# A change to a kernel

A Trainium2 kernel in raw Bass. Each change is traced through the code before it is run; then its result is given, and at the end why.

## The kernel

This version passes the check below. Parts that the changes do not touch are left out, as marked.

~~~python
from contextlib import ExitStack
import numpy as np
import concourse.bass as bass
from concourse import mybir
F32 = mybir.dt.float32
BF16 = mybir.dt.bfloat16
F32R = mybir.dt.float32r
ALU = mybir.AluOpType
ACT = mybir.ActivationFunctionType
AX = mybir.AxisListType
B, S, D = 4, 1024, 128
NH, DK = 16, 8
HQ = 4
NG = NH // HQ
NQ = B * NG
T = 128
TB = S // T
NT = B * TB
CH = 512
NP = 3
KR = NP * NP * DK
KM = KR + NP
VW = 32
NE, NI = 7, 352
EX = NE + 1
IC = [(0, 128), (128, 128), (256, 96)]
EPS = 1e-5
SCALE = float(DK) ** -0.5
LOW = -3.0e38
CG = CH // T
STEPS = [(c, k, max(0, k - CG * c) * T) for c in range(S // CH) for k in range(CG * (c + 1))]
NS = len(STEPS)
PIECES = []
for _h in range(HQ):
# ... lines 35 to 41 left out
NM = len(PIECES)
EARLY = NM // HQ
SLOTS = 3
STEP_COST, PIECE_COST = 60, 120
SHIFT_SLOT = (NS - 3) * SLOTS
RING = 3
# ... lines 48 to 52 left out
    slots, total = [], 0
    for s, (_, _, q0) in enumerate(STEPS):
# ... lines 55 to 57 left out
    scale = total / sum(PIECE_COST + x[3] for x in PIECES)
    plan, at = [], 0
    for kind, off, p in pieces + late:
        slot = next((s for end, s in slots if at < end), NS * SLOTS - 1)
# ... lines 62 to 71 left out
        out += [x for x in plan if x[0] == s]
    return out
def adaln_block(nc, x_d, wq_d, wk_d, wv_d, wo_d, sw_g_d, sw_u_d, sw_d_d, wr_d, rb_d, c_d, wmod_d,
                cos_d, sin_d, eye_d, tri_d, out_d):
    KPART = [0, 1, 2, 0, 1]
    qs_d = nc.dram_tensor("q_parts_scratch", [NQ, NP, DK * HQ, S], BF16, kind="Internal").ap()
    ks_d = nc.dram_tensor("k_parts_scratch", [NQ, len(KPART), DK * HQ, S], BF16, kind="Internal").ap()
    ctx = ExitStack()
    with ctx:
        def sb(name, shape, dt=F32, at=None):
            return (at or ctx).enter_context(nc.sbuf_tensor(name, shape, dt))
        def sem(name):
            return ctx.enter_context(nc.semaphore(name))
        xs = sb("xs", [T, NT, D])
        eye = sb("eye", [128, 128])
        wo = sb("wo", [D, D])
        gate_a = sb("gate_a", [128, B, D])
        gate_b = sb("gate_b", [128, B, D])
        mod1 = sb("mod1", [D, 2, B])
        mod2 = sb("mod2", [D, 2, B])
        xn = sb("xn", [T, NT, D])
        o_all = xn[:].rearrange("p t d -> p (t d)").rearrange("p (n k e) -> p n k e", n=NQ, k=TB)
# ... lines 94 to 98 left out
        rb = sb("rb", [128, NE])
        wr = sb("wr", [D, NE])
# ... lines 101 to 106 left out
        tri = sb("tri", [T, CH], at=att)
# ... lines 108 to 115 left out
        wq = sb("wq", [D, 2, D], at=pre)
        wk = sb("wk", [D, 2, D], at=pre)
        wv = sb("wv", [D, D], at=pre)
# ... lines 119 to 121 left out
        wmod = sb("wmod", [D, 6, D], at=pre)
        mag = sb("mag", [128, 2, B * D], at=pre)
        cos = sb("cos", [128, S], at=pre)
        sin = sb("sin", [128, S], at=pre)
# ... lines 126 to 130 left out
        moe = ctx
        h2_hi = sb("h2_hi", [D, NT * T], F32R, at=moe)
        h2_lo = sb("h2_lo", [D, NT * T], F32R, at=moe)
        w_raw = sb("w_raw", [D, 2, 2, NI], at=moe)
        w_hi = sb("w_hi", [D, EX, 2, NI], F32R, at=moe)
        w_lo = sb("w_lo", [D, EX, 2, NI], F32R, at=moe)
        wd = sb("wd", [128, EX, len(IC), D], at=moe)
        o_tile = sb("o_tile", [T, NT, D], at=moe)
        oT = sb("oT", [D, 2, CH], at=moe)
        att_o = sb("att_o", [T, 2, CH], at=moe)
        logit = sb("logit", [T, NT, NE], at=moe)
        prob = sb("prob", [T, NT, NE], at=moe)
        rank = sb("rank", [T, NT, NE], at=moe)
        beats = sb("beats", [T, NT, NE], at=moe)
        rsum = sb("rsum", [T, NT], at=moe)
        route = sb("route", [T, NT, NE], at=moe)
        sg = sb("sg", [128, 3, CH], at=moe)
        hid = sb("hid", [128, 2, len(IC), CH], at=moe)
        acc = sb("acc", [T, 2, CG, D], at=moe)
        ps = ctx.enter_context(nc.psum_tensor("ps", [128, 8, CH], F32))
        s_in0 = sem("s_in0")
        s_in = sem("s_in")
        s_x = [sem(f"s_x_row{b}") for b in range(B)]
        s_link = sem("s_link")
# ... lines 155 to 161 left out
        s_seen_act, s_seen_pool, s_seen_dve = sem("s_seen_act"), sem("s_seen_pool"), sem("s_seen_dve")
# ... lines 163 to 200 left out
        s_lg_free = sem("s_lg_free")
# ... lines 202 to 206 left out
        s_wlo = sem("s_wlo")
        s_wd = sem("s_wd")
        s_gu = sem("s_gu")
        s_silu = sem("s_silu")
        s_hid = sem("s_hid")
        s_dn = sem("s_dn")
        s_dn_free = sem("s_dn_free")
        s_res = sem("s_res")
        s_out = sem("s_out")
        block = ctx.enter_context(nc.Block())
        def quad(i, r):
            return 3 * i + r
        def third(i, r):
            return i + r // 3
        FULL = ring_plan(True, True, True)
        FIRST = ring_plan(False, True, True)
        PRE = [("max", 0, p) for p in range(NM)] + [("shift", 0, None)] + [("max", 1, p) for p in range(EARLY)]
# ... lines 224 to 226 left out
        RL = len(FULL)
# ... lines 228 to 249 left out
                    body(i, r)
            for r in (1, 2, 3):
                body(4, r)
        @block.sync
        def _(sp):
            for dst, src in ((c_t[:], c_d), (wmod[:], wmod_d.rearrange("k (j f) -> k j f", j=6)),
                             (eye[:], eye_d)):
                sp.dma_start(dst, src).then_inc(s_in0, 16)
            xv = x_d.rearrange("(t p) d -> p t d", p=T)
            for b in range(B):
                sp.dma_start(xs[:, b * TB:(b + 1) * TB, :], xv[:, b * TB:(b + 1) * TB, :]).then_inc(s_x[b], 16)
            for dst, src in ((wq[:], wq_d.rearrange("j k m -> k j m")), (wk[:], wk_d.rearrange("j k m -> k j m")),
                             (wv[:], wv_d), (cos[:], cos_d), (sin[:], sin_d), (wo[:], wo_d), (tri[:], tri_d),
                             (wr[:], wr_d), (rb[:], rb_d[0:1, :].to_broadcast((128, NE)))):
                sp.dma_start(dst, src).then_inc(s_in, 16)
            with sp.Fori(0, B) as b:
                for u in range(2):
                    for w, (scr, kept) in enumerate(((qs_d, range(NP)), (ks_d, KPART))):
                        sp.wait_ge(s_parts, (b * 2 + u) * 2 + w + 1)
                        for slot, p in enumerate(kept):
                            dst = scr[bass.ds(b * NG, NG), slot, :, u * CH:(u + 1) * CH]
# ... lines 271 to 285 left out
            for u in range(2):
                sp.wait_ge(s_spill[u], B * 16 * (NP + len(KPART)) + 16)
            sp.wait_ge(s_fill, 1)
            for r in range(2):
                load_quad(0, r)
            load_shift(0, 0)
            def body(i, r):
                n = quad(i, r)
                if not (isinstance(i, int) and n + 2 >= NQ):
                    if not (isinstance(i, int) and n == 0):
                        sp.wait_ge(s_scores, n * (2 * NS))
                    load_quad(i, r + 2)
                if not (isinstance(i, int) and n + 1 >= NQ):
                    load_shift(i, r + 1)
            quads(sp, body)
            sp.wait_ge(s_ring_free, ring_base(0, NQ) + 1)
            for c, (i0, w) in enumerate(IC):
                sp.dma_start(wd[0:w, :, c, :], sw_d_d[:, i0:i0 + w, :].rearrange("e p h -> p e h")).then_inc(s_wd, 16)
            for e in range(EX):
                if e >= 2:
                    sp.wait_ge(s_wlo, e - 1)
                sp.dma_start(w_raw[:, e % 2, 0, :], sw_g_d[e, :, :]).then_inc(s_wraw[e % 2], 16)
                sp.dma_start(w_raw[:, e % 2, 1, :], sw_u_d[e, :, :]).then_inc(s_wraw[e % 2], 16)
            ov = out_d.rearrange("(t p) d -> p t d", p=T)
            with sp.Fori(0, B) as b:
                for u in range(2):
                    sp.wait_ge(s_res, b * 2 + u + 1)
                    sp.dma_start(ov[:, bass.ds(b * TB + u * CG, CG), :],
                                 xs[:, bass.ds(b * TB + u * CG, CG), :]).then_inc(s_out, 16)
            sp.wait_ge(s_out, 16 * 2 * B)
        @block.gpsimd
        def _(pool):
            for m in range(3):
                nc.gpsimd.memset(ka[m][64:KM, :], 1.0)
# ... lines 320 to 335 left out
            def body(i, r):
                n = quad(i, r)
                if not (isinstance(i, int) and n + 1 >= NQ):
                    if not (isinstance(i, int) and n == 0):
                        pool.wait_ge(s_pv, n * NS - (NS - 1))
                    values(i, r + 1)
                for s, (c, k, q0) in enumerate(STEPS):
                    if k < CG * c:
                        continue
                    pool.wait_ge(s_exp, n * (2 * NS) + 2 * (s + 1))
                    pool.sem_inc(s_seen_pool, 1)
                    p = probs[s % 4][:, :, 0:T]
                    nc.gpsimd.affine_select(out=p, in_=p, compare_op=ALU.is_ge, fill=0.0, base=0,
                                            pattern=[[0, HQ], [1, T]], channel_multiplier=-1).then_inc(s_mask, 1)
            quads(pool, body)
            for e in range(EX):
                pool.wait_ge(s_whi, e + 1)
                nc.gpsimd.tensor_tensor(w_lo[:, e, :, :], w_raw[:, e % 2, :, :], w_hi[:, e, :, :].bitcast(F32),
                                        ALU.subtract).then_inc(s_wlo, 1)
        @block.scalar
        def _(act):
            act.wait_ge(s_in0, 48)
            nc.scalar.activation(c_s[:], c_t[:], ACT.Silu).then_inc(s_csilu, 1)
            act.wait_ge(s_var, 1)
            nc.scalar.activation(rstd[:], rstd[:], ACT.Sqrt).then_inc(s_std, 1)
            act.wait_ge(s_mod, 1)
# ... lines 362 to 391 left out
            def body(i, r):
                n = quad(i, r)
                first = isinstance(i, int) and n == 0
                for s, (c, k, q0) in enumerate(STEPS):
                    if not (first and s < 4):
                        act.wait_ge(s_pv, n * NS + s - 3)
                    for h in range(2):
                        act.wait_ge(s_scores, n * (2 * NS) + 2 * s + h + 1)
                        nc.scalar.activation(probs[s % 4][:, 2 * h:2 * h + 2, 0:CH - q0], ps[:, 2 * h:2 * h + 2, q0:CH],
                                             ACT.Exp, scale=SCALE).then_inc(s_exp, 1)
                    if s == 1 and not first:
                        copy_out(i, r - 1, 1, None)
                    if s == 5:
                        copy_out(i, r, 0, None)
# ... lines 406 to 428 left out
            for e in range(EX // 2, EX):
                first_part(e)
            act.wait_ge(s_max7, 1)
            nc.scalar.activation(prob[:], logit[:], ACT.Exp).then_inc(s_exp7, 1)
            with act.Fori(0, B) as b:
                for u in range(2):
                    for e in range(EX):
                        for c, (i0, w) in enumerate(IC):
                            g = (b * 2 + u) * (EX * len(IC)) + e * len(IC) + c
                            act.wait_ge(s_gu, g + 1)
                            act.wait_ge(s_hid, g + 1)
                            nc.scalar.activation(sg[0:w, c, :], ps[0:w, 2 * c, :], ACT.Silu).then_inc(s_silu, 1)
        @block.vector
        def _(dve):
            chain = [0]
            def link(ins):
                chain[0] += 1
                ins.then_inc(s_link, 1)
                dve.wait_ge(s_link, chain[0])
            V = nc.vector
# ... lines 449 to 451 left out
            dve.sem_inc(s_gated, 2)
            dve.sem_inc(s_lg_free, 2)
            dve.sem_inc(s_hid, len(IC))
            dve.sem_inc(s_dn_free, 2)
            for u in range(2):
                dve.sem_inc(s_spill[u], 16)
            def tile_stats(t0, count):
                for j in range(count):
                    V.bn_stats(stats[:, bass.ds(t0 + j, 1), :].rearrange("p o s -> p (o s)"),
                               xs[:, bass.ds(t0 + j, 1), :].rearrange("p o s -> p (o s)"))
# ... lines 462 to 498 left out
                link(V.tensor_tensor(mag[:, 1, :], ps[:, bank, :], mag[:, 1, :], ALU.max))
                link(V.scalar_tensor_tensor(g[:].rearrange("p b d -> p (b d)"), mag[:, 0, :], -1.0, mag[:, 1, :],
                                            ALU.add, ALU.mult))
            dve.sem_inc(s_mod, 1)
            dve.wait_ge(s_in, 16 * 9)
            with dve.Fori(0, B) as b:
                for u in range(2):
                    n = b * 2 + u
                    dve.wait_ge(s_spill[u], b * (16 * (NP + len(KPART))) + 16)
                    part = [[qk_parts[:, u, w, p, :] for p in range(NP)] for w in range(2)]
                    ra = [rot[:, u, w, 0, :] for w in range(2)]
# ... lines 510 to 540 left out
            AUX = 7
# ... lines 542 to 612 left out
            def body(i, r):
                n = quad(i, r)
                plan = plan_of(i, r)
                lk = [0]
                first = isinstance(i, int) and n == 0
                lbase = l0 if first else n * AUX + (l0 - 2)
                rbase = ring_base(i, r)
                for k, (s, kind, off, what) in enumerate(plan):
                    if k and kind == "norm" and plan[k - 1][1] == "norm":
                        dve.wait_ge(s_ring_free, rbase + k)
                    dve.wait_ge(s_ring, rbase + (k + 1))
                    ring_item(i, r, k, kind, off, what, (lbase, lk))
                    if kind == "max" and what == NM - 1:
                        dve.wait_ge(s_ring_free, rbase + (k + 1))
                        full_max((r + off) % 3)
# ... lines 628 to 635 left out
            def tile_pair(b, u):
                return b * TB + u * CG
# ... lines 638 to 685 left out
                    V.tensor_tensor(beats[:, :, j + 1:NE], pj.to_broadcast((T, NT, NE - 1 - j)), prob[:, :, j + 1:NE], ALU.is_ge)
                link(V.memset(beats[:, :, j:j + 1], 0.0))
                link(V.tensor_tensor(rank[:], rank[:], beats[:], ALU.add))
            link(V.tensor_scalar(rank[:], rank[:], 1.5, None, ALU.is_lt))
            link(V.tensor_tensor(prob[:], prob[:], rank[:], ALU.mult))
            link(V.reduce_sum(rsum[:], prob[:], AX.X))
            link(V.reciprocal(rsum[:], rsum[:]))
            link(V.tensor_tensor(route[:], prob[:], rsum[:].unsqueeze(2).to_broadcast((T, NT, NE)), ALU.mult))
            base4 = chain[0]
            def gather(b, u, e):
                d = (b * 2 + u) * EX + e
                dve.wait_ge(s_dn, d + 1)
                src = ps[:, 6 + e % 2, :].rearrange("p (j d) -> p j d", j=CG)
                if e == 0:
                    V.tensor_copy(acc[:, u, :, :], src).then_inc(s_dn_free, 1)
                else:
                    dve.wait_ge(s_dn_free, d + 2)
                    for j in range(CG):
                        w = route[:, bass.ds(b * TB + (u * CG + j), 1), e - 1]
                        last = V.scalar_tensor_tensor(acc[:, u, j, :], src[:, j, :], w, acc[:, u, j, :],
                                                      ALU.mult, ALU.add)
                    last.then_inc(s_dn_free, 1)
            def finish(b, u):
                n = b * 2 + u
                dve.wait_ge(s_dn_free, (n + 1) * EX + 2)
                V.tensor_tensor(acc[:, u, :, :], acc[:, u, :, :], gate_b[:, bass.ds(b, 1), :].to_broadcast((T, CG, D)),
                                ALU.mult).then_inc(s_link, 1)
                dve.wait_ge(s_link, n + (base4 + 1))
                xt = xs[:, bass.ds(tile_pair(b, u), CG), :]
                V.tensor_tensor(xt, xt, acc[:, u, :, :], ALU.add).then_inc(s_res, 1)
            with dve.Fori(0, B) as b:
                for u in range(2):
                    for e in range(EX):
                        for c, (i0, w) in enumerate(IC):
                            g = (b * 2 + u) * (EX * len(IC)) + e * len(IC) + c
                            dve.wait_ge(s_silu, g + 1)
                            V.tensor_tensor(hid[0:w, e % 2, c, :], sg[0:w, c, :], ps[0:w, 2 * c + 1, :],
                                            ALU.mult).then_inc(s_hid, 1)
                        if e:
                            gather(b, u, e - 1)
                    gather(b, u, EX - 1)
                    finish(b, u)
        @block.tensor
        def _(pe):
            MM = nc.tensor.matmul
            pe.wait_ge(s_in0, 48)
            pe.wait_ge(s_csilu, 1)
            for k, j in enumerate((0, 1, 3, 4)):
                MM(ps[:, 0, k * B:(k + 1) * B], wmod[:, j, :], c_s[:], start=True, stop=True)
            pe.wait_ge(s_cb, 1)
            for bank, j in ((1, 2), (2, 5)):
                for b in range(B):
                    last = MM(ps[:, bank, b * D:(b + 1) * D], c_b[:, b, :], wmod[:, j, :], start=True, stop=True)
            last.then_inc(s_modps, 1)
            pe.wait_ge(s_mod, 1)
            pe.wait_ge(s_in, 16 * 9)
            for b in range(B):
                for u in range(2):
                    n = b * 2 + u
# ... lines 745 to 863 left out
                    for j in range(CG):
                        last = MM(ps[:, 6 + u, j * NE:(j + 1) * NE], hT[:, u, j * T:(j + 1) * T], wr[:], start=True, stop=True)
                    last.then_inc(s_lg, 1)
            pe.wait_ge(s_lg_free, 2 + 2 * B)
            pe.wait_ge(s_split2, 2 * B)
            pe.wait_ge(s_wlo, EX)
            pe.wait_ge(s_wd, 16 * len(IC))
            def down(b, u, e):
                d = (b * 2 + u) * EX + e
                pe.wait_ge(s_hid, (d + 2) * len(IC))
                pe.wait_ge(s_dn_free, d + 1)
                for j in range(CG):
                    for c, (i0, w) in enumerate(IC):
                        last = MM(ps[:, 6 + e % 2, j * D:(j + 1) * D], hid[0:w, e % 2, c, j * T:(j + 1) * T],
                                  wd[0:w, e, c, :], start=(c == 0), stop=(c == len(IC) - 1))
                last.then_inc(s_dn, 1)
            with pe.Fori(0, B) as b:
                for u in range(2):
                    cols = bass.ds((b * 2 + u) * CH, CH)
                    for e in range(EX):
                        d = (b * 2 + u) * EX + e
                        for c, (i0, w) in enumerate(IC):
                            pe.wait_ge(s_hid, d * len(IC) + c + 1)
                            for g in range(2):
                                trio = ((w_hi, h2_hi), (w_lo, h2_hi), (w_hi, h2_lo))
                                for k, (wt, ht) in enumerate(trio):
                                    last = MM(ps[0:w, 2 * c + g, :], wt[:, e, g, i0:i0 + w], ht[:, cols],
                                              start=(k == 0), stop=(k == 2))
                            last.then_inc(s_gu, 1)
                        if e:
                            down(b, u, e - 1)
                    down(b, u, EX - 1)
_INS = ["x", "wq", "wk", "wv", "wo", "gate", "up", "down", "wr", "rb", "c", "wmod", "cos", "sin", "eye", "tri"]
def kernel(L0_attn_x, L0_attn_W_q, L0_attn_W_k, L0_attn_W_v, L0_attn_W_o, L0_ffn_sg, L0_ffn_su, L0_ffn_sd,
           L0_ffn_rg, L0_ffn_ru, L0_ffn_rd, L0_ffn_wr, L0_ffn_rb, L0_c, L0_wmod):
    import concourse.bacc as bacc
    from concourse.bass_utils import run_bass_kernel_spmd
    def rows(w, swap):
        w = np.asarray(w).reshape(NG, HQ, DK, D)
        if swap:
            w = w[:, :, [d ^ 1 for d in range(DK)], :]
        return w.transpose(0, 2, 1, 3).reshape(D, D).T
    def both(w):
        return np.stack([rows(w, False), rows(w, True)])
# ... lines 908 to 910 left out
    cos = np.cos(ang)[:, dim // 2].T
    sin = np.sin(ang)[:, dim // 2].T * np.where(dim % 2 == 0, -1.0, 1.0)[:, None]
    tri = np.zeros((T, CH), np.float32)
    tri[:, CH - T:] = np.where(np.arange(T)[None, :] > np.arange(T)[:, None], LOW, 0.0)
    def experts(shared, routed):
        return np.concatenate([np.asarray(shared)[None], np.asarray(routed)])
    vals = [
        np.asarray(L0_attn_x).reshape(B * S, D), both(L0_attn_W_q), both(L0_attn_W_k),
        np.asarray(L0_attn_W_v).T, np.asarray(L0_attn_W_o).T,
        experts(L0_ffn_sg, L0_ffn_rg).transpose(0, 2, 1), experts(L0_ffn_su, L0_ffn_ru).transpose(0, 2, 1),
        experts(L0_ffn_sd, L0_ffn_rd).transpose(0, 2, 1), np.asarray(L0_ffn_wr).T,
        np.asarray(L0_ffn_rb).reshape(1, NE), np.asarray(L0_c).T, np.asarray(L0_wmod),
        cos.astype(np.float32), sin.astype(np.float32), np.eye(128, dtype=np.float32), tri,
    ]
    nc = bacc.Bacc("TRN2", target_bir_lowering=False, num_devices=1)
    arrays, args = {}, []
    for name, a in zip(_INS, vals):
        a = np.ascontiguousarray(a)
        arrays[f"in_{name}"] = a
        args.append(nc.dram_tensor(f"in_{name}", a.shape, mybir.dt.from_np(a.dtype), kind="ExternalInput").ap())
    out = nc.dram_tensor("out", (B * S, D), F32, kind="ExternalOutput").ap()
# ... lines 932 to 935 left out
~~~

## The check

Each version is built for the chip and then run in the instruction-level simulator with its race detector on. The run must end, and the outputs must be finite and agree with the reference within bounds. A version can fail by a data race, a semaphore race, a deadlock, NaN or inf, wrong values, a read of memory that it has not written, or a refusal by the build. The simulator fills memory that was never written with NaN and refuses most reads of bytes that still belong to an earlier tile.

## Change 1, to the kernel above

~~~diff
--- before.py
+++ after.py
@@ -4,6 +4,7 @@
 from concourse import mybir
 F32 = mybir.dt.float32
 BF16 = mybir.dt.bfloat16
+I32 = mybir.dt.int32
 F32R = mybir.dt.float32r
 ALU = mybir.AluOpType
 ACT = mybir.ActivationFunctionType
@@ -28,6 +29,15 @@
 SCALE = float(DK) ** -0.5
 LOW = -3.0e38
 CG = CH // T
+TOP = 2
+ST = (TOP * B * S + NE * (T - 1)) // T
+RW = D + 2 * NE
+assert ST % 2 == 0
+CST, _at = {}, 0
+for _name, _w in (("before", T), ("ones", T), ("steps", NT), ("tiles", ST), ("token", NT), ("pad", RW), ("spare", ST)):
+    CST[_name] = (_at, _w)
+    _at += _w
+CSTW = _at
 STEPS = [(c, k, max(0, k - CG * c) * T) for c in range(S // CH) for k in range(CG * (c + 1))]
 NS = len(STEPS)
 PIECES = []
@@ -72,10 +82,12 @@
         out += [x for x in plan if x[0] == s]
     return out
 def adaln_block(nc, x_d, wq_d, wk_d, wv_d, wo_d, sw_g_d, sw_u_d, sw_d_d, wr_d, rb_d, c_d, wmod_d,
-                cos_d, sin_d, eye_d, tri_d, out_d):
+                cos_d, sin_d, eye_d, tri_d, cst_d, out_d):
     KPART = [0, 1, 2, 0, 1]
     qs_d = nc.dram_tensor("q_parts_scratch", [NQ, NP, DK * HQ, S], BF16, kind="Internal").ap()
     ks_d = nc.dram_tensor("k_parts_scratch", [NQ, len(KPART), DK * HQ, S], BF16, kind="Internal").ap()
+    slot_d = nc.dram_tensor("slot_rows_scratch", [ST * T, RW], F32, kind="Internal").ap()
+    y_d = nc.dram_tensor("routed_results_scratch", [TOP * B * S + ST * T, D], F32, kind="Internal").ap()
     ctx = ExitStack()
     with ctx:
         def sb(name, shape, dt=F32, at=None):
@@ -87,6 +99,8 @@
         wo = sb("wo", [D, D])
         gate_a = sb("gate_a", [128, B, D])
         gate_b = sb("gate_b", [128, B, D])
+        mod2_rows = sb("mod2_rows", [128, 2, B, D])
+        cst = sb("cst", [128, CSTW])
         mod1 = sb("mod1", [D, 2, B])
         mod2 = sb("mod2", [D, 2, B])
         xn = sb("xn", [T, NT, D])
@@ -135,7 +149,8 @@
         w_hi = sb("w_hi", [D, EX, 2, NI], F32R, at=moe)
         w_lo = sb("w_lo", [D, EX, 2, NI], F32R, at=moe)
         wd = sb("wd", [128, EX, len(IC), D], at=moe)
-        o_tile = sb("o_tile", [T, NT, D], at=moe)
+        rows = sb("rows", [T, NT, RW], at=moe)
+        o_tile = rows[:, :, 0:D]
         oT = sb("oT", [D, 2, CH], at=moe)
         att_o = sb("att_o", [T, 2, CH], at=moe)
         logit = sb("logit", [T, NT, NE], at=moe)
@@ -143,10 +158,35 @@
         rank = sb("rank", [T, NT, NE], at=moe)
         beats = sb("beats", [T, NT, NE], at=moe)
         rsum = sb("rsum", [T, NT], at=moe)
-        route = sb("route", [T, NT, NE], at=moe)
-        sg = sb("sg", [128, 3, CH], at=moe)
-        hid = sb("hid", [128, 2, len(IC), CH], at=moe)
+        sel = sb("sel", [T, NT, NE], at=moe)
+        tot = sb("tot", [T, NT, NE], at=moe)
+        scan = sb("scan", [T, 2, NT, NE], at=moe)
+        reached = sb("reached", [T, NE, NT], at=moe)
+        tcount = sb("tcount", [T, NE], at=moe)
+        tend = sb("tend", [T, 2, NE], at=moe)
+        tbase = sb("tbase", [T, NE], at=moe)
+        passed = sb("passed", [1, ST, NE], at=moe)
+        expert_f = sb("expert_f", [1, ST], at=moe)
+        expert = sb("expert", [1, ST], I32, at=moe)
+        slot_f = sb("slot_f", [T, TOP, NT], at=moe)
+        slot = sb("slot", [T, TOP, NT], I32, at=moe)
         acc = sb("acc", [T, 2, CG, D], at=moe)
+        sg = sb("sg", [128, 2, NI], at=moe)
+        srow = sb("srow", [T, 2, RW], at=moe)
+        s_weight = sb("s_weight", [T, ST], at=moe)
+        s_dest_f = sb("s_dest_f", [T, ST], at=moe)
+        s_dest = sb("s_dest", [T, 2], I32, at=moe)
+        shared_only = ExitStack()
+        sgs = sb("sgs", [128, 3, CH], at=shared_only)
+        hid = sb("hid", [128, 2, len(IC), CH], at=shared_only)
+        shared_only.close()
+        h_hi = sb("h_hi", [D, 2, T], F32R, at=moe)
+        h_lo = sb("h_lo", [D, 2, T], F32R, at=moe)
+        hid_s = sb("hid_s", [T, 2, NI], at=moe)
+        hidT = sb("hidT", [128, 2, len(IC), T], at=moe)
+        y_s = sb("y_s", [T, 2, D], at=moe)
+        y_in = [h2_hi[:].bitcast(F32).rearrange("p (t d) -> p t d", t=NT),
+                h2_lo[:].bitcast(F32).rearrange("p (t d) -> p t d", t=NT)]
         ps = ctx.enter_context(nc.psum_tensor("ps", [128, 8, CH], F32))
         s_in0 = sem("s_in0")
         s_in = sem("s_in")
@@ -211,6 +251,27 @@
         s_hid = sem("s_hid")
         s_dn = sem("s_dn")
         s_dn_free = sem("s_dn_free")
+        s_shared = sem("s_shared")
+        s_sel = sem("s_sel")
+        s_prefix = sem("s_prefix")
+        s_slot = sem("s_slot")
+        s_pad_out = sem("s_pad_out")
+        s_scatter = sem("s_scatter")
+        s_srow = [sem(f"s_srow{j}") for j in range(2)]
+        s_rowT = sem("s_rowT")
+        s_meta = sem("s_meta")
+        s_h_hi = sem("s_h_hi")
+        s_h_lo = sem("s_h_lo")
+        s_sgu = sem("s_sgu")
+        s_ssilu = sem("s_ssilu")
+        s_shid = sem("s_shid")
+        s_shidT = sem("s_shidT")
+        s_hidT = sem("s_hidT")
+        s_sdn = sem("s_sdn")
+        s_y = sem("s_y")
+        s_dest_i = sem("s_dest_i")
+        s_y_out = [sem(f"s_y_out{j}") for j in range(2)]
+        s_y_in = [sem(f"s_y_in{b}") for b in range(B)]
         s_res = sem("s_res")
         s_out = sem("s_out")
         block = ctx.enter_context(nc.Block())
@@ -250,6 +311,22 @@
                     body(i, r)
             for r in (1, 2, 3):
                 body(4, r)
+        def slot_steps(eng, first, last, body):
+            for s in range(first, 4):
+                body(0, s)
+            with eng.Fori(2, ST // 2 - 2) as i:
+                for r in range(2):
+                    body(i, r)
+            for s in range(ST - 4, last + 1):
+                body(0, s)
+        def tile(i, r, lag):
+            t = 2 * i + (r - lag)
+            if isinstance(t, int) and not 0 <= t < ST:
+                return None
+            return t, (r - lag) % 2, i + (r - lag) // 2
+        def needs(eng, semaphore, value):
+            if not (isinstance(value, int) and value <= 0):
+                eng.wait_ge(semaphore, value)
         @block.sync
         def _(sp):
             for dst, src in ((c_t[:], c_d), (wmod[:], wmod_d.rearrange("k (j f) -> k j f", j=6)),
@@ -260,7 +337,7 @@
                 sp.dma_start(xs[:, b * TB:(b + 1) * TB, :], xv[:, b * TB:(b + 1) * TB, :]).then_inc(s_x[b], 16)
             for dst, src in ((wq[:], wq_d.rearrange("j k m -> k j m")), (wk[:], wk_d.rearrange("j k m -> k j m")),
                              (wv[:], wv_d), (cos[:], cos_d), (sin[:], sin_d), (wo[:], wo_d), (tri[:], tri_d),
-                             (wr[:], wr_d), (rb[:], rb_d[0:1, :].to_broadcast((128, NE)))):
+                             (wr[:], wr_d), (rb[:], rb_d[0:1, :].to_broadcast((128, NE))), (cst[:], cst_d)):
                 sp.dma_start(dst, src).then_inc(s_in, 16)
             with sp.Fori(0, B) as b:
                 for u in range(2):
@@ -289,6 +366,10 @@
             for r in range(2):
                 load_quad(0, r)
             load_shift(0, 0)
+            pad0, _ = CST["pad"]
+            sp.wait_ge(s_in, 16 * 10)
+            sp.dma_start(slot_d.rearrange("(t p) c -> p t c", p=T),
+                         cst[:, pad0:pad0 + RW].unsqueeze(1).to_broadcast((T, ST, RW))).then_inc(s_pad_out, 16)
             def body(i, r):
                 n = quad(i, r)
                 if not (isinstance(i, int) and n + 2 >= NQ):
@@ -306,12 +387,25 @@
                     sp.wait_ge(s_wlo, e - 1)
                 sp.dma_start(w_raw[:, e % 2, 0, :], sw_g_d[e, :, :]).then_inc(s_wraw[e % 2], 16)
                 sp.dma_start(w_raw[:, e % 2, 1, :], sw_u_d[e, :, :]).then_inc(s_wraw[e % 2], 16)
+            sp.wait_ge(s_scatter, 16 * TOP * NT)
+            def load_rows(i, r):
+                at = tile(i, r, -3)
+                if at:
+                    t, j, times = at
+                    needs(sp, s_rowT, t - 1)
+                    needs(sp, s_meta, t - 1)
+                    sp.dma_start(srow[:, j, :], slot_d[bass.ds(t * T, T), :]).then_inc(s_srow[j], 16)
+            slot_steps(sp, -3, ST - 4, load_rows)
+            yv = y_d[0:TOP * B * S, :].rearrange("(k t p) d -> k p t d", k=TOP, p=T)
+            for j in range(2):
+                sp.wait_ge(s_y_out[j], 16 * (ST // 2))
+            for b in range(B):
+                for k in range(TOP):
+                    sp.dma_start(y_in[k][:, b * TB:(b + 1) * TB, :], yv[k, :, b * TB:(b + 1) * TB, :]).then_inc(s_y_in[b], 16)
             ov = out_d.rearrange("(t p) d -> p t d", p=T)
-            with sp.Fori(0, B) as b:
-                for u in range(2):
-                    sp.wait_ge(s_res, b * 2 + u + 1)
-                    sp.dma_start(ov[:, bass.ds(b * TB + u * CG, CG), :],
-                                 xs[:, bass.ds(b * TB + u * CG, CG), :]).then_inc(s_out, 16)
+            for n in range(2 * B):
+                sp.wait_ge(s_res, n + 1)
+                sp.dma_start(ov[:, n * CG:(n + 1) * CG, :], xs[:, n * CG:(n + 1) * CG, :]).then_inc(s_out, 16)
             sp.wait_ge(s_out, 16 * 2 * B)
         @block.gpsimd
         def _(pool):
@@ -352,6 +446,32 @@
                 pool.wait_ge(s_whi, e + 1)
                 nc.gpsimd.tensor_tensor(w_lo[:, e, :, :], w_raw[:, e % 2, :, :], w_hi[:, e, :, :].bitcast(F32),
                                         ALU.subtract).then_inc(s_wlo, 1)
+            pool.wait_ge(s_pad_out, 16)
+            pool.wait_ge(s_slot, 1)
+            for t in range(NT):
+                for k in range(TOP):
+                    nc.gpsimd.indirect_dma_start(slot_d, bass.IndirectOffsetOnAxis(ap=slot[:, k, t:t + 1], axis=0),
+                                                 rows[:, t, :], None).then_inc(s_scatter, 16)
+            def slot_step(i, r):
+                at = tile(i, r, -1)
+                if at:
+                    t, j, times = at
+                    pool.wait_ge(s_srow[j], 16 * times + 16)
+                    e = pool.value_load(expert[0:1, bass.ds(t, 1)], min_val=0, max_val=NE - 1)
+                    nc.gpsimd.tensor_copy(s_weight[:, bass.ds(t, 1)], srow[:, j, bass.ds(D + e, 1)])
+                    nc.gpsimd.tensor_tensor(s_dest_f[:, bass.ds(t, 1)], srow[:, j, bass.ds(D + NE + e, 1)],
+                                            cst[:, bass.ds(CST["spare"][0] + t, 1)], ALU.add).then_inc(s_meta, 1)
+                at = tile(i, r, 2)
+                if at:
+                    t, j, times = at
+                    needs(pool, s_y_out[j], 16 * times)
+                    nc.gpsimd.tensor_copy(s_dest[:, j:j + 1], s_dest_f[:, bass.ds(t, 1)]).then_inc(s_dest_i, 1)
+                    pool.wait_ge(s_dest_i, t + 1)
+                    pool.wait_ge(s_y, t + 1)
+                    pool.sem_inc(s_seen_pool, 1)
+                    nc.gpsimd.indirect_dma_start(y_d, bass.IndirectOffsetOnAxis(ap=s_dest[:, j:j + 1], axis=0),
+                                                 y_s[:, j, :], None).then_inc(s_y_out[j], 16)
+            slot_steps(pool, -1, ST + 1, slot_step)
         @block.scalar
         def _(act):
             act.wait_ge(s_in0, 48)
@@ -432,12 +552,41 @@
             nc.scalar.activation(prob[:], logit[:], ACT.Exp).then_inc(s_exp7, 1)
             with act.Fori(0, B) as b:
                 for u in range(2):
-                    for e in range(EX):
-                        for c, (i0, w) in enumerate(IC):
-                            g = (b * 2 + u) * (EX * len(IC)) + e * len(IC) + c
-                            act.wait_ge(s_gu, g + 1)
-                            act.wait_ge(s_hid, g + 1)
-                            nc.scalar.activation(sg[0:w, c, :], ps[0:w, 2 * c, :], ACT.Silu).then_inc(s_silu, 1)
+                    for c, (i0, w) in enumerate(IC):
+                        g = (b * 2 + u) * len(IC) + c
+                        act.wait_ge(s_gu, g + 1)
+                        act.wait_ge(s_hid, g + 1)
+                        nc.scalar.activation(sgs[0:w, c, :], ps[0:w, 2 * c, :], ACT.Silu).then_inc(s_silu, 1)
+            def slot_step(i, r):
+                at = tile(i, r, -1)
+                if at:
+                    t, j, _ = at
+                    act.wait_ge(s_rowT, t + 1)
+                    needs(act, s_sgu, t - 1)
+                    nc.scalar.activation(h_hi[:, j, :], ps[:, 0, 0:T], ACT.Copy).then_inc(s_h_hi, 1)
+                at = tile(i, r, 2)
+                if at:
+                    t, j, times = at
+                    act.wait_ge(s_sdn, t + 1)
+                    act.wait_ge(s_meta, t + 1)
+                    needs(act, s_y_out[j], 16 * times)
+                    act.sem_inc(s_seen_act, 1)
+                    nc.scalar.activation(y_s[:, j, :], ps[:, 6, 0:D], ACT.Copy, scale=s_weight[:, bass.ds(t, 1)]).then_inc(s_y, 1)
+                at = tile(i, r, 0)
+                if at:
+                    t, j, _ = at
+                    act.wait_ge(s_sgu, t + 1)
+                    needs(act, s_shid, t - 1)
+                    nc.scalar.activation(sg[:, j, :], ps[:, 1 + 2 * j, 0:NI], ACT.Silu).then_inc(s_ssilu, 1)
+                at = tile(i, r, 1)
+                if at:
+                    t, j, _ = at
+                    act.wait_ge(s_shidT, t + 1)
+                    needs(act, s_sdn, t - 1)
+                    nc.scalar.activation(hidT[:, j, 0:2, :], ps[:, 5, 0:2 * T].rearrange("p (c t) -> p c t", c=2), ACT.Copy)
+                    w = IC[2][1]
+                    nc.scalar.activation(hidT[0:w, j, 2, :], ps[0:w, 5, 2 * T:3 * T], ACT.Copy).then_inc(s_hidT, 1)
+            slot_steps(act, -1, ST + 1, slot_step)
         @block.vector
         def _(dve):
             chain = [0]
@@ -452,7 +601,7 @@
             dve.sem_inc(s_gated, 2)
             dve.sem_inc(s_lg_free, 2)
             dve.sem_inc(s_hid, len(IC))
-            dve.sem_inc(s_dn_free, 2)
+            dve.sem_inc(s_dn_free, 1)
             for u in range(2):
                 dve.sem_inc(s_spill[u], 16)
             def tile_stats(t0, count):
@@ -499,8 +648,10 @@
                 link(V.tensor_tensor(mag[:, 1, :], ps[:, bank, :], mag[:, 1, :], ALU.max))
                 link(V.scalar_tensor_tensor(g[:].rearrange("p b d -> p (b d)"), mag[:, 0, :], -1.0, mag[:, 1, :],
                                             ALU.add, ALU.mult))
+            link(V.tensor_copy(mod2_rows[:, 0, :, :], ps[:, 3, :].rearrange("p (b d) -> p b d", b=B)))
+            link(V.tensor_scalar(mod2_rows[:, 1, :, :], ps[:, 4, :].rearrange("p (b d) -> p b d", b=B), 1.0, None, ALU.add))
             dve.sem_inc(s_mod, 1)
-            dve.wait_ge(s_in, 16 * 9)
+            dve.wait_ge(s_in, 16 * 10)
             with dve.Fori(0, B) as b:
                 for u in range(2):
                     n = b * 2 + u
@@ -686,45 +837,96 @@
                     V.tensor_tensor(beats[:, :, j + 1:NE], pj.to_broadcast((T, NT, NE - 1 - j)), prob[:, :, j + 1:NE], ALU.is_ge)
                 link(V.memset(beats[:, :, j:j + 1], 0.0))
                 link(V.tensor_tensor(rank[:], rank[:], beats[:], ALU.add))
-            link(V.tensor_scalar(rank[:], rank[:], 1.5, None, ALU.is_lt))
-            link(V.tensor_tensor(prob[:], prob[:], rank[:], ALU.mult))
+            V.tensor_scalar(sel[:], rank[:], TOP - 0.5, None, ALU.is_lt).then_inc(s_sel, 1)
+            dve.wait_ge(s_sel, 1)
+            for b in range(B):
+                V.tensor_tensor(rows[:, b * TB:(b + 1) * TB, 0:D], xn[:, b * TB:(b + 1) * TB, :],
+                                mod2_rows[:, 1, b:b + 1, :].to_broadcast((T, TB, D)), ALU.mult)
+            link(V.tensor_tensor(prob[:], prob[:], sel[:], ALU.mult))
+            for b in range(B):
+                V.tensor_tensor(rows[:, b * TB:(b + 1) * TB, 0:D], rows[:, b * TB:(b + 1) * TB, 0:D],
+                                mod2_rows[:, 0, b:b + 1, :].to_broadcast((T, TB, D)), ALU.add)
             link(V.reduce_sum(rsum[:], prob[:], AX.X))
             link(V.reciprocal(rsum[:], rsum[:]))
-            link(V.tensor_tensor(route[:], prob[:], rsum[:].unsqueeze(2).to_broadcast((T, NT, NE)), ALU.mult))
+            V.tensor_tensor(rows[:, :, D:D + NE], prob[:], rsum[:].unsqueeze(2).to_broadcast((T, NT, NE)), ALU.mult)
+            def table(name, p=128):
+                at, w = CST[name]
+                return cst[0:p, at:at + w]
+            V.scalar_tensor_tensor(rows[:, :, D + NE:RW], rank[:], float(B * S),
+                                   table("token").unsqueeze(2).to_broadcast((T, NT, NE)), ALU.mult, ALU.add)
+            dve.wait_ge(s_prefix, 1)
+            before = ps[:, 2, 0:NT * NE].rearrange("p (t e) -> p t e", t=NT)
+            total = ps[:, 2, NT * NE:2 * NT * NE].rearrange("p (t e) -> p t e", t=NT)
+            V.tensor_copy(tot[:], total)
+            link(V.tensor_copy(scan[:, 0, :, :], total))
+            cur, step = 0, 1
+            while step < NT:
+                V.tensor_copy(scan[:, 1 - cur, 0:step, :], scan[:, cur, 0:step, :])
+                link(V.tensor_tensor(scan[:, 1 - cur, step:NT, :], scan[:, cur, step:NT, :],
+                                     scan[:, cur, 0:NT - step, :], ALU.add))
+                cur, step = 1 - cur, 2 * step
+            incl = scan[:, cur, :, :]
+            link(V.tensor_tensor(reached[:], incl[:, NT - 1, :].unsqueeze(2).to_broadcast((T, NE, NT)),
+                                 table("steps").unsqueeze(1).to_broadcast((T, NE, NT)), ALU.is_gt))
+            link(V.reduce_sum(tcount[:], reached[:], AX.X))
+            link(V.tensor_copy(tend[:, 0, :], tcount[:]))
+            cur_e, step = 0, 1
+            while step < NE:
+                V.tensor_copy(tend[:, 1 - cur_e, 0:step], tend[:, cur_e, 0:step])
+                link(V.tensor_tensor(tend[:, 1 - cur_e, step:NE], tend[:, cur_e, step:NE],
+                                     tend[:, cur_e, 0:NE - step], ALU.add))
+                cur_e, step = 1 - cur_e, 2 * step
+            end = tend[:, cur_e, :]
+            link(V.tensor_tensor(tbase[:], end, tcount[:], ALU.subtract))
+            link(V.tensor_scalar(tbase[:], tbase[:], float(T), None, ALU.mult))
+            link(V.tensor_tensor(tot[:], incl, tot[:], ALU.subtract))
+            link(V.tensor_tensor(tot[:], tot[:], before, ALU.add))
+            link(V.tensor_tensor(tot[:], tot[:], tbase[:].unsqueeze(1).to_broadcast((T, NT, NE)), ALU.add))
+            link(V.tensor_tensor(rows[:, :, D + NE:RW], rows[:, :, D + NE:RW], tot[:], ALU.subtract))
+            for k in range(TOP):
+                link(V.tensor_scalar(sel[:], rank[:], float(k), None, ALU.is_equal))
+                link(V.tensor_tensor(beats[:], sel[:], tot[:], ALU.mult))
+                link(V.reduce_sum(slot_f[:, k, :], beats[:], AX.X))
+            V.tensor_copy(slot[:], slot_f[:])
+            link(V.tensor_tensor(passed[:], table("tiles", 1).unsqueeze(2).to_broadcast((1, ST, NE)),
+                                 end[0:1, :].unsqueeze(1).to_broadcast((1, ST, NE)), ALU.is_ge))
+            link(V.reduce_sum(expert_f[:], passed[:], AX.X))
+            V.tensor_scalar(expert[:], expert_f[:], float(NE - 1), None, ALU.min).then_inc(s_slot, 1)
             base4 = chain[0]
-            def gather(b, u, e):
-                d = (b * 2 + u) * EX + e
-                dve.wait_ge(s_dn, d + 1)
-                src = ps[:, 6 + e % 2, :].rearrange("p (j d) -> p j d", j=CG)
-                if e == 0:
-                    V.tensor_copy(acc[:, u, :, :], src).then_inc(s_dn_free, 1)
-                else:
-                    dve.wait_ge(s_dn_free, d + 2)
-                    for j in range(CG):
-                        w = route[:, bass.ds(b * TB + (u * CG + j), 1), e - 1]
-                        last = V.scalar_tensor_tensor(acc[:, u, j, :], src[:, j, :], w, acc[:, u, j, :],
-                                                      ALU.mult, ALU.add)
-                    last.then_inc(s_dn_free, 1)
-            def finish(b, u):
-                n = b * 2 + u
-                dve.wait_ge(s_dn_free, (n + 1) * EX + 2)
-                V.tensor_tensor(acc[:, u, :, :], acc[:, u, :, :], gate_b[:, bass.ds(b, 1), :].to_broadcast((T, CG, D)),
-                                ALU.mult).then_inc(s_link, 1)
-                dve.wait_ge(s_link, n + (base4 + 1))
-                xt = xs[:, bass.ds(tile_pair(b, u), CG), :]
-                V.tensor_tensor(xt, xt, acc[:, u, :, :], ALU.add).then_inc(s_res, 1)
             with dve.Fori(0, B) as b:
                 for u in range(2):
-                    for e in range(EX):
-                        for c, (i0, w) in enumerate(IC):
-                            g = (b * 2 + u) * (EX * len(IC)) + e * len(IC) + c
-                            dve.wait_ge(s_silu, g + 1)
-                            V.tensor_tensor(hid[0:w, e % 2, c, :], sg[0:w, c, :], ps[0:w, 2 * c + 1, :],
-                                            ALU.mult).then_inc(s_hid, 1)
-                        if e:
-                            gather(b, u, e - 1)
-                    gather(b, u, EX - 1)
-                    finish(b, u)
+                    n = b * 2 + u
+                    for c, (i0, w) in enumerate(IC):
+                        dve.wait_ge(s_silu, n * len(IC) + c + 1)
+                        V.tensor_tensor(hid[0:w, u, c, :], sgs[0:w, c, :], ps[0:w, 2 * c + 1, :], ALU.mult).then_inc(s_hid, 1)
+                    dve.wait_ge(s_dn, n + 1)
+                    V.tensor_tensor(acc[:, u, :, :], ps[:, 6, :].rearrange("p (j d) -> p j d", j=CG),
+                                    gate_b[:, bass.ds(b, 1), :].to_broadcast((T, CG, D)), ALU.mult).then_inc(s_dn_free, 1)
+                    dve.wait_ge(s_dn_free, n + 2)
+                    xt = xs[:, bass.ds(tile_pair(b, u), CG), :]
+                    V.tensor_tensor(xt, xt, acc[:, u, :, :], ALU.add).then_inc(s_shared, 1)
+            def slot_step(i, r):
+                at = tile(i, r, -1)
+                if at:
+                    t, j, _ = at
+                    dve.wait_ge(s_h_hi, t + 1)
+                    V.tensor_tensor(h_lo[:, j, :], ps[:, 0, 0:T], h_hi[:, j, :].bitcast(F32), ALU.subtract).then_inc(s_h_lo, 1)
+                at = tile(i, r, 0)
+                if at:
+                    t, j, _ = at
+                    dve.wait_ge(s_ssilu, t + 1)
+                    needs(dve, s_shidT, t - 1)
+                    V.tensor_tensor(hid_s[:, j, :], sg[:, j, :], ps[:, 2 + 2 * j, 0:NI], ALU.mult).then_inc(s_shid, 1)
+            slot_steps(dve, -1, ST + 1, slot_step)
+            dve.wait_ge(s_shared, 2 * B)
+            for n in range(2 * B):
+                b, ts = n // 2, slice(n * CG, (n + 1) * CG)
+                if n % 2 == 0:
+                    dve.wait_ge(s_y_in[b], 16 * TOP)
+                link(V.tensor_tensor(acc[:, n % 2, :, :], y_in[0][:, ts, :], y_in[1][:, ts, :], ALU.add))
+                link(V.tensor_tensor(acc[:, n % 2, :, :], acc[:, n % 2, :, :], gate_b[:, b:b + 1, :].to_broadcast((T, CG, D)),
+                                     ALU.mult))
+                V.tensor_tensor(xs[:, ts, :], xs[:, ts, :], acc[:, n % 2, :, :], ALU.add).then_inc(s_res, 1)
         @block.tensor
         def _(pe):
             MM = nc.tensor.matmul
@@ -733,12 +935,12 @@
             for k, j in enumerate((0, 1, 3, 4)):
                 MM(ps[:, 0, k * B:(k + 1) * B], wmod[:, j, :], c_s[:], start=True, stop=True)
             pe.wait_ge(s_cb, 1)
-            for bank, j in ((1, 2), (2, 5)):
+            for bank, j in ((1, 2), (2, 5), (3, 3), (4, 4)):
                 for b in range(B):
                     last = MM(ps[:, bank, b * D:(b + 1) * D], c_b[:, b, :], wmod[:, j, :], start=True, stop=True)
             last.then_inc(s_modps, 1)
             pe.wait_ge(s_mod, 1)
-            pe.wait_ge(s_in, 16 * 9)
+            pe.wait_ge(s_in, 16 * 10)
             for b in range(B):
                 for u in range(2):
                     n = b * 2 + u
@@ -864,36 +1066,81 @@
                     for j in range(CG):
                         last = MM(ps[:, 6 + u, j * NE:(j + 1) * NE], hT[:, u, j * T:(j + 1) * T], wr[:], start=True, stop=True)
                     last.then_inc(s_lg, 1)
-            pe.wait_ge(s_lg_free, 2 + 2 * B)
+            pe.wait_ge(s_sel, 1)
+            for name, at in (("before", 0), ("ones", 1)):
+                c0, w = CST[name]
+                last = MM(ps[:, 2, at * NT * NE:(at + 1) * NT * NE], cst[:, c0:c0 + w],
+                          sel[:].rearrange("p t e -> p (t e)"), start=True, stop=True)
+            last.then_inc(s_prefix, 1)
+            pe.wait_ge(s_slot, 1)
             pe.wait_ge(s_split2, 2 * B)
-            pe.wait_ge(s_wlo, EX)
+            pe.wait_ge(s_wlo, 1)
             pe.wait_ge(s_wd, 16 * len(IC))
-            def down(b, u, e):
-                d = (b * 2 + u) * EX + e
-                pe.wait_ge(s_hid, (d + 2) * len(IC))
-                pe.wait_ge(s_dn_free, d + 1)
+            def gate_up(b, u):
+                n = b * 2 + u
+                cols = bass.ds(n * CH, CH)
+                for c, (i0, w) in enumerate(IC):
+                    pe.wait_ge(s_hid, n * len(IC) + c + 1)
+                    for g in range(2):
+                        trio = ((w_hi, h2_hi), (w_lo, h2_hi), (w_hi, h2_lo))
+                        for k, (wt, ht) in enumerate(trio):
+                            last = MM(ps[0:w, 2 * c + g, :], wt[:, 0, g, i0:i0 + w], ht[:, cols],
+                                      start=(k == 0), stop=(k == 2))
+                    last.then_inc(s_gu, 1)
+            def down(n, u):
+                pe.wait_ge(s_hid, (n + 2) * len(IC))
+                pe.wait_ge(s_dn_free, n + 1)
                 for j in range(CG):
                     for c, (i0, w) in enumerate(IC):
-                        last = MM(ps[:, 6 + e % 2, j * D:(j + 1) * D], hid[0:w, e % 2, c, j * T:(j + 1) * T],
-                                  wd[0:w, e, c, :], start=(c == 0), stop=(c == len(IC) - 1))
+                        last = MM(ps[:, 6, j * D:(j + 1) * D], hid[0:w, u, c, j * T:(j + 1) * T],
+                                  wd[0:w, 0, c, :], start=(c == 0), stop=(c == len(IC) - 1))
                 last.then_inc(s_dn, 1)
             with pe.Fori(0, B) as b:
                 for u in range(2):
-                    cols = bass.ds((b * 2 + u) * CH, CH)
-                    for e in range(EX):
-                        d = (b * 2 + u) * EX + e
-                        for c, (i0, w) in enumerate(IC):
-                            pe.wait_ge(s_hid, d * len(IC) + c + 1)
-                            for g in range(2):
-                                trio = ((w_hi, h2_hi), (w_lo, h2_hi), (w_hi, h2_lo))
-                                for k, (wt, ht) in enumerate(trio):
-                                    last = MM(ps[0:w, 2 * c + g, :], wt[:, e, g, i0:i0 + w], ht[:, cols],
-                                              start=(k == 0), stop=(k == 2))
-                            last.then_inc(s_gu, 1)
-                        if e:
-                            down(b, u, e - 1)
-                    down(b, u, EX - 1)
-_INS = ["x", "wq", "wk", "wv", "wo", "gate", "up", "down", "wr", "rb", "c", "wmod", "cos", "sin", "eye", "tri"]
+                    gate_up(b, u)
+                    down(b * 2 + u, u)
+            pe.wait_ge(s_shared, 2 * B)
+            pe.wait_ge(s_wlo, EX)
+            def expert_of(t):
+                return pe.value_load(expert[0:1, bass.ds(t, 1)], min_val=0, max_val=NE - 1)
+            def slot_step(i, r):
+                at = tile(i, r, -1)
+                if at:
+                    t, j, times = at
+                    pe.wait_ge(s_srow[j], 16 * times + 16)
+                    needs(pe, s_h_lo, t)
+                    nc.tensor.transpose(ps[:, 0, 0:T], srow[:, j, 0:D], eye[:]).then_inc(s_rowT, 1)
+                at = tile(i, r, 0)
+                if at:
+                    t, j, _ = at
+                    e = expert_of(t)
+                    pe.wait_ge(s_h_lo, t + 1)
+                    needs(pe, s_shid, t - 1)
+                    for k, (ht, wt) in enumerate(((h_hi, w_hi), (h_hi, w_lo), (h_lo, w_hi))):
+                        for g in range(2):
+                            last = MM(ps[:, 1 + 2 * j + g, 0:NI], ht[:, j, :], wt[:, bass.ds(e + 1, 1), g, :],
+                                      start=(k == 0), stop=(k == 2))
+                    last.then_inc(s_sgu, 1)
+                at = tile(i, r, 2)
+                if at:
+                    t, j, _ = at
+                    e = expert_of(t)
+                    pe.wait_ge(s_hidT, t + 1)
+                    needs(pe, s_y, t)
+                    for c, (i0, w) in enumerate(IC):
+                        last = MM(ps[:, 6, 0:D], hidT[0:w, j, c, :], wd[0:w, bass.ds(e + 1, 1), c, :],
+                                  start=(c == 0), stop=(c == len(IC) - 1))
+                    last.then_inc(s_sdn, 1)
+                at = tile(i, r, 1)
+                if at:
+                    t, j, _ = at
+                    pe.wait_ge(s_shid, t + 1)
+                    needs(pe, s_hidT, t)
+                    for c, (i0, w) in enumerate(IC):
+                        last = nc.tensor.transpose(ps[0:w, 5, c * T:(c + 1) * T], hid_s[:, j, i0:i0 + w], eye[:])
+                    last.then_inc(s_shidT, 1)
+            slot_steps(pe, -1, ST + 1, slot_step)
+_INS = ["x", "wq", "wk", "wv", "wo", "gate", "up", "down", "wr", "rb", "c", "wmod", "cos", "sin", "eye", "tri", "cst"]
 def kernel(L0_attn_x, L0_attn_W_q, L0_attn_W_k, L0_attn_W_v, L0_attn_W_o, L0_ffn_sg, L0_ffn_su, L0_ffn_sd,
            L0_ffn_rg, L0_ffn_ru, L0_ffn_rd, L0_ffn_wr, L0_ffn_rb, L0_c, L0_wmod):
     import concourse.bacc as bacc
@@ -912,6 +1159,12 @@
     sin = np.sin(ang)[:, dim // 2].T * np.where(dim % 2 == 0, -1.0, 1.0)[:, None]
     tri = np.zeros((T, CH), np.float32)
     tri[:, CH - T:] = np.where(np.arange(T)[None, :] > np.arange(T)[:, None], LOW, 0.0)
+    cst = {"before": np.arange(T)[:, None] < np.arange(T)[None, :], "ones": np.ones((T, T)),
+           "steps": np.tile(T * np.arange(NT), (T, 1)), "tiles": np.tile(np.arange(ST), (T, 1)),
+           "token": np.arange(T)[:, None] + T * np.arange(NT)[None, :] - TOP * B * S,
+           "pad": np.zeros((T, RW)),
+           "spare": TOP * B * S + np.arange(T)[:, None] + T * np.arange(ST)[None, :]}
+    cst = np.concatenate([cst[name] for name in CST], axis=1).astype(np.float32)
     def experts(shared, routed):
         return np.concatenate([np.asarray(shared)[None], np.asarray(routed)])
     vals = [
@@ -920,7 +1173,7 @@
         experts(L0_ffn_sg, L0_ffn_rg).transpose(0, 2, 1), experts(L0_ffn_su, L0_ffn_ru).transpose(0, 2, 1),
         experts(L0_ffn_sd, L0_ffn_rd).transpose(0, 2, 1), np.asarray(L0_ffn_wr).T,
         np.asarray(L0_ffn_rb).reshape(1, NE), np.asarray(L0_c).T, np.asarray(L0_wmod),
-        cos.astype(np.float32), sin.astype(np.float32), np.eye(128, dtype=np.float32), tri,
+        cos.astype(np.float32), sin.astype(np.float32), np.eye(128, dtype=np.float32), tri, cst,
     ]
     nc = bacc.Bacc("TRN2", target_bir_lowering=False, num_devices=1)
     arrays, args = {}, []
~~~

### Trace

1. The diff, in order.
   - Constants: `TOP=2`, `ST=(8192+889)//128=70`, `RW=142`, and `CST` with widths 128, 128, 32, 70, 32, 142, 70, so `CSTW=602`.
   - DRAM: `slot_d` [8960,142] and `y_d` [17152,128].
   - SBUF: adds `mod2_rows`, `cst`, `rows` (`o_tile` becomes a view), the routing tables, `srow`, `s_weight`, `s_dest*`, `h_hi/h_lo`, `hid_s`, `hidT`, `y_s`. `sgs/hid` sit in `shared_only`, closed before `h_hi`.
   - Sync: a tenth `s_in` DMA, pad fill, row loads, y loads, static output.
   - Pool: scatters, per-tile metadata, y scatter.
   - Act, DVE, PE: the shared expert alone, then a software pipeline over 70 tiles. PSUM banks 0 to 6.
   - DVE: `mod2_rows` from banks 3 and 4, and slot computation from bank 2.
   - Host: `cst`.

2. Loop coverage. `slot_steps(-1, ST+1)` runs static s=-1..3, then `Fori(2, 33)` with r 0,1 giving 2i+r = 4..65, then static 66..71. `tile(0, s, lag)` gives t=s-lag. For lag -3, first=-3 and last=66: t=0..6, then 7..68, then s=66 gives 69. Total 70 tiles. In the loop at lag -3, r=0, j=(0+3)%2=1, times=i+1; t=2i+3, so times=(t-1)/2. That agrees. In static steps i=0 and times=(s-lag)//2=t//2. Lag 2, r=1: t=2i-1, j=(-1)%2=1, times=i-1=t//2. That agrees.

3. Space. Outside the scopes, `mod2_rows` adds 2*4*128*4=4096 bytes and `cst` 2408. The large moe buffers: `h2_hi/lo` 32768, `w_raw` 5632, `w_hi/w_lo` 45056, `wd` 8*3*128*4=12288, `rows` 32*142*4=18176. With `xs`, `xn` at 16384 each, is the total near the limit? `h2_hi` is [128, 4096] fp32 = 16384 each, 32768 for both. Removed: `route` 1024, `sg` 6144, `hid` 12288, `o_tile` 16384. Added: `rows` 18176, `sel`, `tot` 2048, `scan` 2048, `reached` 896, `passed` 1960, `expert*` 560, `slot*` 512, `sg` 2816, `srow` 1136, `s_weight`, `s_dest_f` 560, then the union of the pair (18432) with `h_hi..y_s` (1024+2816+3072+1024 and `h_lo` 1024 = 8960). `moe = ctx` at function level while left-out lines hold the attention buffers, so the total cannot be formed.

4. Stack order. `shared_only.close()` frees `sgs/hid`, and `h_hi`.. reuse their bytes. The allocator is given a close in LIFO position, and `ps` comes after, in PSUM. The remaining peak is that of the larger pair, within 18432. `hid` starts at +6144; `h_hi` [2,128] takes 0..1023, `h_lo` to 2047, `hid_s` to 4863, `hidT` to 7935, `y_s` to 8959. Hazard: is `h_hi` written while `sgs` or `hid` is still read? Act writes `h_hi` after `s_rowT>=1`. PE's transpose follows `pe.wait_ge(s_shared, 2*B)`, and `s_shared=8` follows all DVE reads of `sgs`; PE's reads of `hid` precede `s_dn`, which DVE waits. All aliased writes descend from that wait.

5. Shared expert counts. `s_hid` starts at 3. `gate_up` n, c waits n*3+c+1: for n=0 1,2,3, met by the seed; for n=1, 4..6, after the DVE reads of n=0. `down` n waits (n+2)*3=6 for n=0. `s_dn_free` seed 1, down waits n+1, DVE incs to n+2. Act's `s_hid>=g+1` protects `sgs[c]`: g=3 needs 4, which is DVE's read of g=0. `hid[u]` rewrite at n+2 needs down n done: DVE waited `s_dn>=n+1`. `acc[:,u]` is rewritten two rounds later; the read by the `xs` add at round n is covered by DVE's `s_dn_free` wait of round n+1, and the RAW by that of round n.

6. Removed `pe.wait_ge(s_lg_free, 2+2*B)`. It guarded banks 6 and 7 (logits) against overwriting by down. Now `pe.wait_ge(s_sel,1)` stands in; `s_sel` comes after DVE's processing of `prob`, itself from the copied logits. Bank 2 written for prefix: earlier readers of bank 2 are partly left out; `s_sel` comes late on DVE, while Act's Exp of prob is what feeds it, so earlier Act work is behind too. `gate_up` writes bank 2 after `s_slot`, which follows DVE's bank-2 reads.

7. Early banks 3 and 4. PE fills them before `s_modps`; DVE reads after. `V.tensor_copy(mod2_rows[:,0], ps[:,3])` is j=3 (shift), bank 4 is j=4 (scale)+1. Is `c_b` a broadcast of silu(c)? Banks 1 and 2 use it alike for gates. `s_mod` follows the links.

   `s_link` is counted: `chain` is host-side and grows with every `link`. Hidden lines use fixed bases such as `l0`; presumably captured from `chain[0]`, partly left out. In the previous version, `base4` was used for loop linking; now `base4` is unused, and the final links after the dynamic loops use `chain[0]`. The new shared loop no longer increments `s_link`, so the count is exact. In-loop attention increments must have been folded in `chain` before the same `link` calls in the router.

8. DVE router part. `V.tensor_scalar(sel...)` reads `rank` after a link. `rows[...,0:D]` mult for 4 b unlinked, followed by `link(prob*sel)`. The next adds read `rows` in place. The link waits only for the last instruction; DVE is in order, so its completion implies the earlier ones. `rows` is also `o_tile`: PE's reads of `o_tile` (transposes) precede the residual and logits, thus `s_sel`. Reads `xn`: is `xn` the second normalised activations at that time? `o_all` aliases `xn` during attention and the second layernorm writes it for h2; `hT` derives from xn with mod2. Left-out lines decide whether `xn` is retained for all 32 tiles; its shape [T, NT, D] holds all.

   `rows[:, :, D+NE:RW]` = rank*4096 + token-8192, token=p+128t; after subtracting `tot` the slot number, the value is rank*4096+token-8192-slot. Pool adds `spare`=8192+p+128t, equal to 8192 plus the slot's number: result rank*4096+token. For padding, 0+spare lies in 8192..17151. All unique.

9. Slots. `before` matrix as lhsT: out[m]=sum over k<m: exclusive prefix. `scan` over 32 steps, 1,2,4,8,16: five rounds. `scan[:,1-cur,0:step]` copy unlinked followed by a linked add; the next reads both after the link. `reached`: count > 128j, j=0..31, giving ceil(count/128), counts up to 4096. `tbase` exclusive times 128. Max tiles: sum of ceil ≤ (8192+7*127)/128, 70. `passed`: tile>=end summed, capped at 6. The unused tiles use expert 6 with weight from pad 0: y=0*finite. Fine.

   `slot` int copy of exact floats. `V.tensor_copy(slot[:])` follows the link on `reduce_sum`. `s_slot` increments on the last DVE instruction. The `rank` equality at k=0,1: ties are ordered, so ranks are distinct.

10. Scatter. Pool waits `s_pad_out>=16` and `s_slot`. All slots unique, so 64 DMAs do not conflict. SP waits `s_scatter` 16*64=1024. The rows' last writes precede `s_slot`.
    SP's pad DMA sits after `load_shift(0,0)`, its own semaphore, and reads `cst`, waited at 160. On that DMA a destination [128, 70, 142] has 8960 descriptors, 560 per engine.

11. SP loads. `load_rows` t waits `s_rowT>=t-1` and `s_meta>=t-1` for slot t-2 reuse. `s_srow[j]` counted 16 per use; could t+2's increment overlap a wait for t? The issue of t+2 needs `s_rowT>=t+1`, after PE waited, and `s_meta>=t+1`, after Pool waited. Clean.
    Pool's `s_meta` is attached only to the second instruction; `s_weight` copy is on the prior one, both with the same partition spans. Act reads `s_weight` after `s_meta`. The skill's GPSIMD page says core k works its own partitions in sequence, and the semaphore gates on all cores' completion.

12. `value_load` of `expert` on Pool: after `s_slot`. On PE: `expert_of(t)` follows `s_slot`. Three loads per loop body on registers; `e+1`, `D+e` as dynamic starts. Dynamic PE operands `wt[:, bass.ds(e+1,1), g, :]` are 3-D [D,1,NI]: against out [T,NI], a size-1 dimension, already used in the form `ds` elsewhere for `gate_b`.

13. Pipeline. Act order at iteration s: h_hi(s+1), y(s-2), silu(s), hidT(s-1). PE order: transpose(s+1), gate/up(s), down(s-2), transposes(s-1). PE transpose t+1 waits `s_h_lo>=t+1`, DVE from the previous iteration. DVE h_lo(t) waits h_hi. Act y(s-2) needs PE down(s-2), which needs `s_hidT>=s-1`, from Act at iteration s-1. Act silu(s) after y(s-2): PE gate/up precedes. No cycle. Pool y-scatter(s-2) needs `s_y`; its meta(s+1) first, needs `s_srow`, SP load t=s+1 needs meta(s-1). Fine. Act y(s-2) needs `s_y_out[j]` for tile s-4, issued by Pool at its iteration s-2. Fine.
    `h_hi[j]` rewrite for t waits `s_sgu>=t-1`. `h_lo[j]` rewrite follows `h_hi`. Bank 0 transposes vs DVE's read: `s_h_lo>=t`. Banks 1..4: t-2's reads by Act and DVE, `s_shid>=t-1`. Act reads bank 1+2j while DVE reads 2+2j: different. Bank 5: `s_hidT>=t`. Bank 6: `s_y>=t`. `sg[j]`: `s_shid>=t-1`.

14. `s_dest[:, j]` rewrite waits `s_y_out[j]>=16*times`. `s_seen_pool` and `s_seen_act` gain increments: each is incremented by one engine only, and no printed line waits on them.

15. End. SP waits `s_y_out[j]>=16*35=560`. `y_in` aliases `h2_hi/lo`, whose last PE reads end before `s_shared`. All y loads wait on DVE per b at 32. Output waits `s_res`. `acc` RAW is linked; `xs` add after `s_shared>=8`. F32R views written by DMA as F32 by bitcast.

16. Weighing. No printed count fails. Precision: h and weights use the same three-term split; the rounding of `rows`, which the top-2 selection does not use, differs slightly from that of `hT`. The riskiest access is `h_hi` reusing `sgs` bytes, closed by `pe.wait_ge(s_shared, 2 * B)`; space and dynamic PE operands remain open at the build. The forecast is a pass.

Verdict before the run: it passes the check (chance of passing: 73 in 100).

### Result

The version passed the check.

## Why change 1 passed

A near version failed with a data race:

~~~text
RaceCondition: Single-core race (core 0)
WRITE(routed_results_scratch) without proper synchronization with prior op WRITE(routed_results_scratch) that updates s_y_out0 to 544, but this WRITE only waited on s_y_out0 >= 528. Both are SDMA packets (numbered per (queue, engine) ring, over the whole run, in the order their producers registered them): prior is packet #130 on SWDGE queue 0 (qPoolDynamic) engine 8; current is packet #131 on SWDGE queue 0 (qPoolDynamic) engine 8: same ring (engine 8), but no packet from #130 up to (not including) #131 carries DMB or WB, and a bit on the later packet itself orders nothing before it. Remedy: DM [cut]
[cut]
~~~

From that version to this one:

~~~diff
--- before.py
+++ after.py
@@ -35,5 +35,5 @@
 assert ST % 2 == 0
 CST, _at = {}, 0
-for _name, _w in (("before", T), ("ones", T), ("steps", NT), ("tiles", ST), ("token", NT), ("pad", RW)):
+for _name, _w in (("before", T), ("ones", T), ("steps", NT), ("tiles", ST), ("token", NT), ("pad", RW), ("spare", ST)):
     CST[_name] = (_at, _w)
     _at += _w
@@ -88,5 +88,5 @@
     ks_d = nc.dram_tensor("k_parts_scratch", [NQ, len(KPART), DK * HQ, S], BF16, kind="Internal").ap()
     slot_d = nc.dram_tensor("slot_rows_scratch", [ST * T, RW], F32, kind="Internal").ap()
-    y_d = nc.dram_tensor("routed_results_scratch", [TOP * B * S + T, D], F32, kind="Internal").ap()
+    y_d = nc.dram_tensor("routed_results_scratch", [TOP * B * S + ST * T, D], F32, kind="Internal").ap()
     ctx = ExitStack()
     with ctx:
@@ -460,5 +460,6 @@
                     e = pool.value_load(expert[0:1, bass.ds(t, 1)], min_val=0, max_val=NE - 1)
                     nc.gpsimd.tensor_copy(s_weight[:, bass.ds(t, 1)], srow[:, j, bass.ds(D + e, 1)])
-                    nc.gpsimd.tensor_copy(s_dest_f[:, bass.ds(t, 1)], srow[:, j, bass.ds(D + NE + e, 1)]).then_inc(s_meta, 1)
+                    nc.gpsimd.tensor_tensor(s_dest_f[:, bass.ds(t, 1)], srow[:, j, bass.ds(D + NE + e, 1)],
+                                            cst[:, bass.ds(CST["spare"][0] + t, 1)], ALU.add).then_inc(s_meta, 1)
                 at = tile(i, r, 2)
                 if at:
@@ -882,4 +883,5 @@
             link(V.tensor_tensor(tot[:], tot[:], before, ALU.add))
             link(V.tensor_tensor(tot[:], tot[:], tbase[:].unsqueeze(1).to_broadcast((T, NT, NE)), ALU.add))
+            link(V.tensor_tensor(rows[:, :, D + NE:RW], rows[:, :, D + NE:RW], tot[:], ALU.subtract))
             for k in range(TOP):
                 link(V.tensor_scalar(sel[:], rank[:], float(k), None, ALU.is_equal))
@@ -1160,6 +1162,7 @@
     cst = {"before": np.arange(T)[:, None] < np.arange(T)[None, :], "ones": np.ones((T, T)),
            "steps": np.tile(T * np.arange(NT), (T, 1)), "tiles": np.tile(np.arange(ST), (T, 1)),
-           "token": np.arange(T)[:, None] + T * np.arange(NT)[None, :],
-           "pad": np.concatenate([np.zeros((T, D + NE)), TOP * B * S + np.tile(np.arange(T)[:, None], (1, NE))], axis=1)}
+           "token": np.arange(T)[:, None] + T * np.arange(NT)[None, :] - TOP * B * S,
+           "pad": np.zeros((T, RW)),
+           "spare": TOP * B * S + np.arange(T)[:, None] + T * np.arange(ST)[None, :]}
     cst = np.concatenate([cst[name] for name in CST], axis=1).astype(np.float32)
     def experts(shared, routed):
~~~

Two result scatters can be in flight together. Before scattering tile t, Pool's only wait on earlier scatters is `needs(pool, s_y_out[j], 16 * times)`, which covers tile t-2 on its own parity, so nothing orders tile t after t-1. Disjoint rows in `y_d` keep this safe.

Real entries land at rank*4096 + token number, with ranks 0 and 1, below 8192. A padding row reads 0 and adds `"spare"`, giving 8192 + p + 128t. Over 70 tiles that covers 8192 to 17151, inside 17152 rows. For real entries, `rows` minus `tot` cancels the slot number that `spare` adds.

The near version's `pad` held 8192 + p for every tile, so two tiles with padding in the same partition wrote one row. The message names two writes to `routed_results_scratch`. The prior one raises `s_y_out0` to 544, the 34th scatter of parity 0, so tile 66. The current one has only the 528 wait that tile 66 itself made, so it is likely tile 67, on `s_y_out1`.

The deciding rule comes from the message and the Trainium skill's DMA page: sharing a queue or engine does not order two DMA writes. SP reads back only `y_d[0:TOP * B * S, :]`, so those colliding rows never reached the output.

On a chip. No chip run of this version is shown, and a pass in the simulator leaves that open.

The trace in hindsight. The forecast was right. Step 8 decided it: spare destinations "8192..17151. All unique". It did not connect this to two scatters in flight; steps 13 and 14 checked buffer reuse, wait cycles and semaphore counts, but not the order of two result scatters, and step 16 named the `h_hi` alias as the main risk.

False in step 3: "`route` 1024", which is 32*7*4 = 896 bytes; "`sel`, `tot` 2048" and "`scan` 2048" are each 1792. False in step 12: "Three loads per loop body"; a body holds two steps, so PE makes four and Pool two.

Steps 3, 6, 7 and 8 leaned on left-out lines: space, earlier bank readers, link bases and the contents of `xn`. The pass settles the build doubts on space and dynamic PE operands.

To carry over. When scatters rotate over two semaphores and each waits only for its own slot's previous use, check that padding rows of neighbouring tiles get different DRAM destinations, even if nobody reads them.
